# A change to a kernel

A Trainium2 kernel in Tile. Each change is traced through the code before it is run; then its result is given, and at the end why.

## The inputs

From the reference program:

~~~python
kernel_name = 'mk_gnn_preln_d2_gnn_r8_20d13c'
~~~

The reference program's inputs, by name, type and shape:

~~~text
x: float32 [1250, 512]
src: int32 [20000]
dst: int32 [20000]
L0_gnn_norm1_g: float32 [512]
L0_gnn_norm1_b: float32 [512]
L0_gnn_norm2_g: float32 [512]
L0_gnn_norm2_b: float32 [512]
L0_gnn_W_conv: float32 [512, 512]
L0_gnn_b_conv: float32 [512]
L0_gnn_Wq: float32 [512, 512]
L0_gnn_Wk: float32 [512, 512]
L0_gnn_Wv: float32 [512, 512]
L0_gnn_Wo: float32 [512, 512]
L0_gnn_proj: float32 [256, 64]
L1_gnn_eps: float32 []
L1_gnn_W1: float32 [512, 1024]
L1_gnn_b1: float32 [1024]
L1_gnn_g1: float32 [1024]
L1_gnn_be1: float32 [1024]
L1_gnn_W2: float32 [1024, 512]
L1_gnn_b2: float32 [512]
L1_gnn_g2: float32 [512]
L1_gnn_be2: float32 [512]
~~~

## The kernel

This version passes the check below. Parts that the changes do not touch are left out, as marked.

~~~python
import itertools
from contextlib import ExitStack
from types import SimpleNamespace
import concourse.bass as bass
import concourse.tile as tile
from concourse import bass_isa, mybir
from concourse.bass import ds
from concourse.masks import make_identity
from concourse._compat import with_exitstack
F32 = mybir.dt.float32
F16 = mybir.dt.float16
F32R = mybir.dt.float32r
I32 = mybir.dt.int32
I16 = mybir.dt.int16
AF = mybir.ActivationFunctionType
ALU = mybir.AluOpType
AX = mybir.AxisListType
PSUM = bass.MemoryType.PSUM
N, D, E = 1250, 512, 20000
HID = 2 * D
KD = D // 128
KH = HID // 128
TOK = 256
HEADS, DH, M = 8, 64, 256
NSPLIT = [(0, 417), (417, 417), (834, 416)]
ESPLIT = [(0, 418), (418, 416), (834, 416)]
BSPLIT = [(0, 512), (512, 512), (1024, 226)]
EPS = 1e-5
KEPS = 1e-6
S = 128
NJ = -(-N // S)
ROWS = [min(S, N - j * S) for j in range(NJ)]
NT = TOK // 128
TG = 10
NGR = N // TG
# ... lines 36 to 42 stand in the diff
TB = 50
BG = TB // TG
HN = 626
NH = HN // 2
P = 125
NB = N // P
NG, NC = 20, 8
W = 128
NW = -(-N // W)
NP = N + W
@with_exitstack
def sorted_graph(ctx: ExitStack, tc: tile.TileContext, ed, x, n1g, n1b, n2g, n2b, wconv, bconv,
                 wq, wk, wv, wo, proj, eps, w1, b1, g1, be1, w2, b2, g2, be2, out):
    nc = tc.nc
    const = ctx.enter_context(tc.tile_pool(name="const", bufs=1))
    nat = ctx.enter_context(tc.tile_pool(name="nat", bufs=1))
    tmp = ctx.enter_context(tc.tile_pool(name="tmp", bufs=2))
    ident, epsc = ed.ident, ed.epsc
    order = tc.keep_in_program_order
    def weight(w, name, pool, tag, **kw):
        k, n = w.shape[0] // 128, w.shape[1]
        t = pool.tile([128, k, n], F32, name=name, tag=tag, **kw)
        nc.sync.dma_start(t, w.rearrange("(k p) n -> p k n", p=128))
        return t
    def layernorm_relu(s, groups, d, done):
        mv = tmp.tile([S, NJ, 2], F32, name="ln_mv")
        rs = tmp.tile([S, NJ], F32, name="ln_rs")
        nb = tmp.tile([S, NJ], F32, name="ln_nb")
        nc.gpsimd.memset(mv, 1.0)
        for js in groups:
            for j in js:
                st = tmp.tile([S, 6], F32, name="ln_st")
                nc.vector.bn_stats(st[:ROWS[j]], s[:ROWS[j], j, :])
                nc.vector.bn_aggr(mv[:ROWS[j], j, :], st[:ROWS[j]])
            g = slice(js[0], js[-1] + 1)
            nc.scalar.activation(rs[:, g], mv[:, g, 1], AF.Sqrt, bias=epsc, scale=1.0)
            nc.vector.reciprocal(rs[:, g], rs[:, g])
            nc.vector.scalar_tensor_tensor(nb[:, g], mv[:, g, 0], -1.0, rs[:, g], op0=ALU.mult, op1=ALU.mult)
            for j in js:
                n = ROWS[j]
                t = d(j)
                nc.scalar.activation(t[:n], s[:n, j, :], AF.Relu, bias=nb[:n, j:j + 1], scale=rs[:n, j:j + 1])
                done(j, t)
    def halves(hi, lo, t):
        nc.scalar.copy(hi, t)
        nc.vector.tensor_tensor(lo, t, hi.bitcast(F32), ALU.subtract)
    def keep_up(n, ps):
        for _ in range(n):
            nc.tensor.matmul(ps, ed.zeros[:, :128], ed.zeros, start=True, stop=True)
    def quarters(t):
        k, n = t.shape[1] // 2, t.shape[2] // 2
        return {(i, j): t[:, j * k:(j + 1) * k, i * n:(i + 1) * n] for i in range(2) for j in range(2)}
    def affine(sb, st, g, b, shift=None):
        mv = tmp.tile([128, 2], F32, name="mv")
        r = tmp.tile([128, 2], F32, name="r")
        nc.vector.bn_aggr(mv, st.rearrange("p i s -> p (i s)"))
        nc.scalar.activation(r[:, 0:1], mv[:, 1:2], AF.Sqrt, bias=epsc, scale=1.0)
        if shift is not None:
            nc.vector.tensor_tensor(mv[:, 0:1], mv[:, 0:1], shift, ALU.add)
        nc.vector.reciprocal(r[:, 0:1], r[:, 0:1])
        nc.vector.tensor_tensor(r[:, 1:2], r[:, 0:1], negT[:, g:g + 1], ALU.mult)
        nc.vector.tensor_tensor(sb[:, 0:1], r[:, 0:1], vT[:, g:g + 1], ALU.mult)
        nc.vector.scalar_tensor_tensor(sb[:, 1:2], mv[:, 0:1], r[:, 1:2], vT[:, b:b + 1], op0=ALU.mult, op1=ALU.add)
    hT = nat.tile([128, KD, N], F32, name="hT", tag="T")
    wide = ctx.enter_context(ExitStack())
    adjp = wide.enter_context(tc.tile_pool(name="adj", bufs=1, side="right"))
    adj = adjp.tile([S, NJ, N], F32R, name="adj")
    hip = wide.enter_context(tc.tile_pool(name="hi", bufs=1, side="right"))
    x1 = hip.tile([S, NJ, D], F32, name="x1", tag="hi")
    att = wide.enter_context(ExitStack())
    ap1 = att.enter_context(tc.tile_pool(name="att", bufs=1))
    ap2 = att.enter_context(tc.tile_pool(name="att2", bufs=2))
    mm = att.enter_context(tc.tile_pool(name="mm", bufs=4, space=PSUM))
    sc = att.enter_context(tc.tile_pool(name="scores", bufs=1, space=PSUM))
    build = ExitStack()
    edge = build.enter_context(tc.tile_pool(name="edge", bufs=1, side="right"))
    ohp = build.enter_context(tc.tile_pool(name="onehot", bufs=2, side="right"))
    accp = build.enter_context(tc.tile_pool(name="acc", bufs=2, space=PSUM))
    def load_x(t, js):
        for j in js:
# ... lines 123 to 126 left out
    load_x(x1, range(NT, NJ))
    wvt = weight(wv, "v", ap2, "w", bufs=1)
    vectors = dict(n1g=n1g, n1b=n1b, n2g=n2g, n2b=n2b, bconv=bconv, b1=b1, g1=g1, be1=be1, b2=b2, g2=g2, be2=be2)
    rows = sum(v.shape[0] // 128 for v in vectors.values())
# ... lines 131 to 134 left out
    for name, v in vectors.items():
        k = v.shape[0] // 128
# ... lines 137 to 145 left out
    va = ap1.tile([128, NT, HEADS, DH + 1], F32, name="va")
    nc.gpsimd.memset(va, 1.0)
    prow, kcol = (t.rearrange("p (b q) i -> p b q i", q=BG) for t in (ed.prow, ed.kcol))
    def onehots(bt, parts=(BG,)):
        op = ohp.tile([128, BG, S, 2], F16, name="op")
        ok = ohp.tile([128, BG, NJ * TG, 2], F16, name="ok")
        q = 0
        for n in parts:
            qs = slice(q, q + n)
            for t, keys, iota in ((op, prow, ed.iop), (ok, kcol, ed.iok)):
                shape = [128, n, iota.shape[1], 2]
                i = nc.vector.tensor_tensor(t[:, qs], iota.unsqueeze(1).to_broadcast(shape),
                                            keys[:, bt, qs].unsqueeze(2).to_broadcast(shape), ALU.is_equal)
# ... lines 159 to 162 left out
    def count(bt, op, ok):
        acc = accp.tile([S, NJ, TB], F32, name="acc")
        for q in range(BG):
            for i in range(2):
                nc.tensor.matmul(acc[:, :, q * TG:(q + 1) * TG], op[:, q, :, i],
                                 ok[:, q, :, i].rearrange("p (j t) -> p j t", t=TG),
                                 start=(q == 0 and i == 0), stop=(q == BG - 1 and i == 1), skip_group_check=True)
        nc.scalar.copy(adj[:, :, bt * TB:(bt + 1) * TB], acc)
    def transposed(j, t):
# ... lines 172 to 175 left out
        nc.scalar.copy(hT[:, :, j * S:j * S + n], ps[:, :, :n])
    def nodes(js):
        layernorm_relu(x1, [js], lambda j: tmp.tile([S, D], F32, name="hn", tag="row"), transposed)
    def first_nodes():
        for j in range(NT):
            transposed(j, ed.x0[:, j, :])
    def features(wt, name):
        tT = ap1.tile([128, KD, TOK], F32, name=f"{name}T", tag="tT")
        dg = ap1.tile([128, NT, HEADS], F32, name=f"{name}_dg")
        pd = mm.tile([HEADS, TOK], F32, name="mm")
        for b in range(KD):
# ... lines 187 to 192 left out
            nc.scalar.activation(tT[:, b, :], ps, AF.Copy, scale=DH ** -0.25)
            sq = ap2.tile([128, TOK], F32, name="sq")
            nc.scalar.activation(sq, tT[:, b, :], AF.Square)
# ... lines 196 to 198 left out
        nc.scalar.copy(d8, pd)
        yield
        ps = mm.tile([128, NT, HEADS], F32, name="mm")
        for t in range(NT):
# ... lines 203 to 212 left out
    kf = ap1.tile([128, NT, HEADS, M], F32, name="kf")
    kmx = ap1.tile([128, NT, HEADS], F32, name="kmx")
    pairs = [(t, b) for t in range(NT) for b in range(KD)]
# ... lines 216 to 219 left out
    def normed(j, engine):
        n = ROWS[j]
        xn = ap2.tile([128, KD, S], F32, name="xn")
        for f in range(KD):
            src, gain, shift = hT[:, f, j * S:j * S + n], gc[:, 0, f:f + 1], gc[:, 1, f:f + 1]
            if engine is nc.scalar:
                nc.scalar.activation(xn[:, f, :n], src, AF.Identity, bias=shift, scale=gain)
# ... lines 227 to 229 left out
    def beside():
# ... lines 231 to 234 left out
        nc.scalar.copy(projT, ps)
        yield
        more = iter(range(NT, NJ))
        def node():
            for j in more:
                nodes([j])
                break
        keys = features(ed.wk, "k")
        try:
            while True:
                next(keys)
# ... lines 246 to 249 left out
        wqt = ed.wk
# ... lines 251 to 253 left out
        nc.scalar.copy(vT, ps)
# ... lines 255 to 260 left out
        for n, (t, b) in enumerate(pairs):
            ps = scores(kT, t, b)
            o = 2 * b
            nc.scalar.copy(kf[:, t, o:o + 2, :], ps)
# ... lines 265 to 268 left out
            if b == KD - 1:
                nc.scalar.copy(va[:, t, :, :DH], pv.rearrange("p (h d) -> p h d", d=DH))
# ... lines 271 to 287 left out
        nc.scalar.activation(gc[:, 0, :], gmv[:, :, 1], AF.Sqrt, bias=epsc, scale=1.0)
# ... lines 289 to 291 left out
        nc.tensor.matmul(kmall, km8.to_broadcast([HEADS, 128]), ident[:HEADS, :HEADS], start=True, stop=True)
        kb = ap1.tile([128, NT, HEADS], F32, name="kb")
        for t in range(NT):
            nc.vector.scalar_tensor_tensor(kb[:, t, :], kmall, -1.0, kdg[:, t, :], op0=ALU.mult, op1=ALU.subtract)
# ... lines 296 to 298 left out
        nc.vector.tensor_tensor(gc[:, 1, :], col["n1b"], gc[:, 1, :], ALU.subtract)
        yield
        todo = iter([(t, o) for t in range(NT) for o in range(HEADS)])
        def exponentials(n):
            for t, o in itertools.islice(todo, n):
                nc.scalar.activation(kf[:, t, o, :], kf[:, t, o, :], AF.Exp, bias=kb[:, t, o:o + 1], scale=1.0)
# ... lines 305 to 315 left out
        exponentials(NT * HEADS)
    qT = []
    rest = beside()
    rest = beside()
    nbt = N // TB
    ahead = onehots(0, (2, 3))
    next(rest)
    for bt in range(nbt):
        oh, ahead = ahead, onehots(bt + 1, (BG,) if bt else (2, 3)) if bt + 1 < nbt else None
        count(bt, *oh)
        if bt % 4 != 3:
            next(rest, None)
    for _ in rest:
# ... lines 329 to 332 left out
    hi = hip.tile([S, NJ, D], F32R, name="hi", tag="hi")
    lo = lop.tile([S, NJ, D], F32R, name="lo", tag="lo")
# ... lines 335 to 354 left out
    ao = ap1.tile([128, NT, HEADS, DH], F32, name="ao")
    qfs, qfTs = {}, {}
    def keyvalue(mb, q4):
        ps = mm.tile([128, 4, DH + 1], F32, name="mm")
        for i in range(4):
            hd = 4 * q4 + i
            for t in range(NT):
                nc.tensor.matmul(ps[:, i, :], kf[:, t, hd, mb * 128:(mb + 1) * 128], va[:, t, hd, :],
                                 start=(t == 0), stop=(t == NT - 1))
        nc.vector.tensor_copy(kv[:, mb, 4 * q4:4 * q4 + 4, :], ps)
    qT, qdg = qT
    def query(n):
# ... lines 367 to 371 left out
        nc.vector.scalar_tensor_tensor(qb, qb, -1.0, qdg[:, t, o:o + 2], op0=ALU.mult, op1=ALU.subtract)
        qf = qfs[n] = ap2.tile([128, 2, M], F32, name="qf")
        for i in range(2):
            nc.scalar.activation(qf[:, i, :], ps[:, i, :], AF.Exp, bias=qb[:, i:i + 1], scale=1.0)
        nc.vector.tensor_scalar(qf, qf, M ** -0.5, KEPS, op0=ALU.mult, op1=ALU.add)
    def turn(n):
# ... lines 378 to 382 left out
        nc.scalar.copy(qfTs[n], pT)
# ... lines 384 to 398 left out
    for i in range(len(pairs) + 2):
# ... lines 400 to 406 left out
        for j in range(2 * i + 1, min(2 * i + 3, NJ)):
# ... lines 408 to 415 left out
    for f in range(KD):
        ps = mm.tile([128, TOK], F32, name="mm")
        for t in range(NT):
            nc.tensor.transpose(ps[:, t * 128:(t + 1) * 128],
                                ao[:, t, 2 * f:2 * f + 2, :].rearrange("p h d -> p (h d)"), ident)
        nc.scalar.copy(aT[:, f, :], ps)
    for b in range(KD):
# ... lines 423 to 426 left out
        bias = col["bconv"][:, b:b + 1]
        nc.scalar.activation(end, ps[:, TOK - 1:], AF.Identity, bias=bias, scale=1.0)
        nc.vector.scalar_tensor_tensor(hT[:, b, :TOK], hT[:, b, :TOK], bias, ps, op0=ALU.add, op1=ALU.add)
        nc.scalar.activation(hT[:, b, TOK:], hT[:, b, TOK:], AF.Identity, bias=end, scale=1.0)
# ... lines 431 to 435 left out
    xs = p2.tile([S, NJ, D], F32, name="xs")
    load_x(xs, range(NJ))
    def add_rows(f):
        fs = slice(f * 128, (f + 1) * 128)
        for j0 in range(0, NJ, 4):
            js = range(j0, min(j0 + 4, NJ))
# ... lines 442 to 451 left out
    st2 = p2.tile([S, NJ, 3, 6], F32, name="st2")
# ... lines 453 to 457 left out
    for f in range(KD):
        fs = slice(f * 128, (f + 1) * 128)
        st = tmp.tile([128, 3, 6], F32, name="st")
        for i, (n0, n) in enumerate(BSPLIT if f == KD - 1 else ESPLIT):
            c = slice(n0, n0 + n)
            ps = banks.pop(0)[:, :n] if banks else mm.tile([128, n], F32, name="mm")
            for part in (hi, lo):
                if part is lo and i == 1 and f > 0:
                    add_rows(f - 1)
                for j, k in enumerate(ROWS):
                    nc.tensor.matmul(ps, part[:k, j, fs], adj[:k, j, c],
                                     start=(part is hi and j == 0), stop=(part is lo and j == NJ - 1))
# ... lines 470 to 476 left out
            if f == KD - 1 and i == 0:
                early(range(6, NJ))
# ... lines 479 to 482 left out
        if f < KD - 1:
            nc.scalar.activation(hT[:, f, :], hT[:, f, :], AF.Identity, bias=sb[:, 1:2], scale=sb[:, 0:1])
    for n0, n in ((0, 128), (128, 384), (1024, 226)):
        nc.scalar.activation(hT[:, f, n0:n0 + n], hT[:, f, n0:n0 + n], AF.Identity, bias=sb[:, 1:2], scale=sb[:, 0:1])
# ... lines 487 to 493 left out
    s1 = ed.x0
    nc.gpsimd.tensor_tensor(s1, left1[1, 0], left1[1, 1], ALU.add)
    nc.gpsimd.tensor_tensor(left1[1, 0], left1[0, 0], left1[1, 0], ALU.subtract)
    h2 = p2.tile([S, NJ, D], F32, name="h2", tag="h2")
    hi = hip.tile([S, NJ, D], F32R, name="hi", tag="hi")
    lo = lop.tile([S, NJ, D], F32R, name="lo", tag="lo")
    zT = nat.tile([128, KD, 2 * HN], F32, name="zT", tag="T")
    nc.gpsimd.memset(zT[:, :, N:], 0.0)
    mv = tmp.tile([S, NJ, 2], F32, name="ln_mv")
    rs = tmp.tile([S, NJ], F32, name="ln_rs")
    nb = tmp.tile([S, NJ], F32, name="ln_nb")
# ... lines 505 to 509 left out
    for g in groups:
# ... lines 511 to 515 left out
        if g[0] == 0 or g[-1] == NJ - 1:
# ... lines 517 to 524 left out
    def root(g):
        w = slice(g[0], g[-1] + 1)
        nc.scalar.activation(rs[:, w], mv[:, w, 1], AF.Sqrt, bias=epsc, scale=1.0)
    def lows(j):
        n = ROWS[j]
        order(nc.vector.tensor_tensor(lo[:n, j, :], h2[:n, j, :], hi[:n, j, :].bitcast(F32), ALU.subtract))
    def quick(j, meanwhile):
        d = tmp.tile([S, D], F32, name="d", tag="row")
        order(nc.vector.tensor_scalar(d, xs[:, j, :], mv[:, j, 0:1], 0.0, op0=ALU.subtract, op1=ALU.max))
        order(nc.vector.reciprocal(rs[:, j:j + 1], rs[:, j:j + 1]))
        order(nc.vector.tensor_scalar(hi[:, j, :], d, rs[:, j:j + 1], None, op0=ALU.mult))
        nc.scalar.activation(h2[:, j, :], d, AF.Copy, scale=rs[:, j:j + 1])
        meanwhile()
    def first():
# ... lines 539 to 550 left out
    quick(0, first)
    quick(1, second)
    for g, after in zip(groups[2:], groups[3:] + ((),)):
        w = slice(g[0], g[-1] + 1)
        order(nc.vector.reciprocal(rs[:, w], rs[:, w]))
        order(nc.vector.scalar_tensor_tensor(nb[:, w], mv[:, w, 0], -1.0, rs[:, w], op0=ALU.mult, op1=ALU.mult))
        for j in g:
            n = ROWS[j]
            for t in (hi, h2):
                nc.scalar.activation(t[:n, j, :], xs[:n, j, :], AF.Relu, bias=nb[:n, j:j + 1], scale=rs[:n, j:j + 1])
# ... lines 561 to 567 left out
    def turn_rows(t, ps):
# ... lines 569 to 574 left out
        nc.scalar.copy(zT[:, :, t * S:t * S + n], ps[:, :, :n])
    def add_sources(t, j, ps, parts):
        n, k = ROWS[t], ROWS[j]
        for part in parts:
            nc.tensor.matmul(ps[:n], adj[:k, j, t * S:t * S + n], part[:k, j, :],
                             start=(part is hi and j == 0), stop=(part is lo and j == NJ - 1))
    gate = tmp.tile([128, 1], F32, name="gate")
    sums = {t: mm.tile([S, D], F32, name="mm") for t in range(6)}
    for j in range(NJ):
# ... lines 584 to 586 left out
    for t in range(6, NJ):
        sums[t] = mm.tile([S, D], F32, name="mm")
        for j in range(NJ):
# ... lines 590 to 594 left out
        for j in range(3 * (t - 6), min(3 * (t - 6) + 3, NJ)):
            n = ROWS[j]
            order(nc.gpsimd.tensor_tensor(xs[:n, j, :], xs[:n, j, :], h2[:n, j, :], ALU.add))
    late = [(t, sums[t]) for t in range(NJ - 2, NJ)]
# ... lines 599 to 605 left out
    def sums_right(engine, r, t1, t2, t3):
        add(engine, t3, r[1, 1], r[1, 0], ALU.subtract)
        add(engine, t2, t3, r[0, 0], ALU.add)
        add(engine, t1, r[1, 0], r[0, 0], ALU.subtract)
    class Dense:
# ... lines 611 to 615 left out
        def multiply(self, p, ks=None, halves=(0, 1)):
            left, right = self.ops[p]
            n = left.shape[1]
            banks, m = self.B if p in (2, 3, 5) else self.A, self.m
            for i in halves:
                for k in range(n) if ks is None else ks:
# ... lines 622 to 629 left out
        def keep(self, p, i):
            t = self.kept[p] = p4.tile([128, 2, NH], F32, name="kept", bufs=4)
            for c in range(2):
                nc.scalar.activation(t[:, c, :], self.A[c], AF.Identity, bias=self.part(i, 0, c)[1], scale=1.0)
# ... lines 634 to 642 left out
        def after(self, p, direct=False):
# ... lines 644 to 654 left out
            elif p == 4:
                for c in range(2):
                    o, b, st, _ = self.part(1, 0, c)
                    nc.scalar.activation(o, self.A[c], AF.Identity, bias=b, scale=1.0)
# ... lines 659 to 672 left out
    add(nc.gpsimd, s2, s1, left1[0, 0], ALU.subtract)
    add(nc.gpsimd, s4, left1[0, 1], s2, ALU.subtract)
# ... lines 675 to 679 left out
    def relu(d, i):
        f, sb = d.norm(i, "g1", "be1")
        nc.scalar.activation(hid[:, f, :], hid[:, f, :], AF.Relu, bias=sb[:, 1:2], scale=sb[:, 0:1])
    sw = None
    later = []
    for m0 in (0, 2):
        d = {c: Dense(ops1, m, KH // 2, hid, "b1") for c, m in zip("ab", (m0, m0 + 1))}
        for p, c in ((1, "a"), (2, "a"), (1, "b"), (2, "b"), (6, "a"), (6, "b"), (5, "a"), (5, "b"), (7, "a"), (7, "b"),
# ... lines 688 to 690 left out
            if late and p == 2:
# ... lines 692 to 694 left out
                add(nc.vector, tz[:, 2], r[0, 1], tz[:, 0], ALU.subtract)
            if p == 4:
                relu(d[c], 1)
            if m0 and (p, c) == (4, "b"):
                sw = p4.tile([128, 3, KH // 2, D // 2], F32, name="sw", tag="tz")
                add(nc.vector, sw[:, 0], left2[1, 0], left2[1, 1], ALU.add)
                add(nc.vector, sw[:, 1], sw[:, 0], left2[0, 0], ALU.subtract)
# ... lines 702 to 709 left out
    add(nc.vector, left2[1, 0], left2[0, 0], left2[1, 0], ALU.subtract)
    add(nc.vector, sw[:, 2], left2[0, 1], sw[:, 1], ALU.subtract)
    def apply(o, sb):
        for i, (n0, n) in enumerate(BSPLIT):
            c = o[:, n0:n0 + n]
            if i == 1:
                nc.scalar.activation(c, c, AF.Identity, bias=sb[:, 1:2], scale=sb[:, 0:1])
# ... lines 717 to 747 left out
    for ks in (ready, [KH // 2 - 1]):
        for d in (a, b):
            for p in (1, 2):
                d.multiply(p, ks)
            if ks != ready:
                d.after(1)
                d.after(2)
    for k in range(KH // 2):
        add(nc.vector, rh[0, 1][:, k, :], rh[0, 1][:, k, :], th[:, 0, k, :], ALU.subtract)
# ... lines 757 to 766 left out
    b.after(4, direct=True)
# ... lines 768 to 777 left out
def any_graph(ctx: ExitStack, tc: tile.TileContext, ed, x, src, dst, n1g, n1b, n2g, n2b, wconv, bconv,
             wq, wk, wv, wo, proj, eps, w1, b1, g1, be1, w2, b2, g2, be2, out):
    nc = tc.nc
    const = ctx.enter_context(tc.tile_pool(name="const", bufs=1))
    nat = ctx.enter_context(tc.tile_pool(name="nat", bufs=1))
    tmp = ctx.enter_context(tc.tile_pool(name="tmp", bufs=2))
# ... lines 784 to 786 left out
    ones = const.tile([128, 128], F32)
    nc.vector.memset(ones, 1.0)
    epsc = const.tile([128, 1], F32)
    nc.vector.memset(epsc, EPS)
    def row(v, name, pool=const):
        t = pool.tile([P, v.shape[0]], F32, name=name)
        nc.sync.dma_start(t, bass.AP(tensor=v.tensor, offset=v.offset, ap=[[0, P], [1, v.shape[0]]]))
        return t
    def weight(w, name, pool, tag):
        k, n = w.shape[0] // 128, w.shape[1]
# ... lines 797 to 799 left out
    def shared(w):
        nc.sync.dma_start(ed.wk, w.rearrange("(k p) n -> p k n", p=128))
        return ed.wk
    def layernorm_relu(s, d):
        st = tmp.tile([P, NB, 6], F32, name="ln_st")
        mv = tmp.tile([P, NB, 2], F32, name="ln_mv")
        rs = tmp.tile([P, NB], F32, name="ln_rs")
        for j in range(NB):
            nc.vector.bn_stats(st[:, j, :], s[:, j, :])
            nc.vector.bn_aggr(mv[:, j, :], st[:, j, :])
            nc.scalar.activation(rs[:, j:j + 1], mv[:, j, 1:2], AF.Sqrt, bias=epsc[:P], scale=1.0)
            nc.vector.reciprocal(rs[:, j:j + 1], rs[:, j:j + 1])
            nc.vector.tensor_scalar(d[:, j, :], s[:, j, :], mv[:, j, 0:1], rs[:, j:j + 1],
                                    op0=ALU.subtract, op1=ALU.mult)
            nc.scalar.activation(d[:, j, :], d[:, j, :], AF.Relu)
    def batchnorm_stats(t, g, in_place):
        mu = stat.tile([P, D], F32, name="stat")
        for j in range(NB):
            nc.tensor.matmul(mu, ones[:P, :P], t[:, j, :], start=(j == 0), stop=(j == NB - 1))
        nc.scalar.activation(mu, mu, AF.Copy, scale=1.0 / N)
        s = stat.tile([P, D], F32, name="stat")
        for j in range(NB):
            c = t[:, j, :] if in_place else tmp.tile([P, D], F32, name="c", tag="row")
            nc.vector.tensor_tensor(c, t[:, j, :], mu, ALU.subtract)
            sq = tmp.tile([P, D], F32, name="sq")
            nc.scalar.activation(sq, c, AF.Square)
            nc.tensor.matmul(s, ones[:P, :P], sq, start=(j == 0), stop=(j == NB - 1))
        sd = tmp.tile([P, D], F32, name="bn_sd", bufs=1)
        nc.scalar.activation(sd, s, AF.Sqrt, bias=epsc[:P], scale=1.0 / N)
# ... lines 829 to 839 left out
    edge = p1.enter_context(tc.tile_pool(name="edge", bufs=1))
    ohp = p1.enter_context(tc.tile_pool(name="onehot", bufs=3))
    mm = p1.enter_context(tc.tile_pool(name="mm", bufs=3, space=PSUM))
    iot = edge.tile([P, N], F16, name="iot")
    ends = edge.tile([P, 2, NG, NC], F32, name="ends")
    table = edge.tile([P, NW, NG, 2, NC], F16, name="table")
    base = edge.tile([1, NW * NG], I32, name="base")
    last = edge.tile([1, 1], I32, name="last")
    with tc.tile_pool(name="prep", bufs=1) as prep:
        raw = []
        for v, name in ((dst, "dst"), (src, "src")):
            t = prep.tile([NG, NC * P], I32, name=f"{name}_i")
            nc.sync.dma_start(t, v.rearrange("(g e) -> g e", g=NG))
            raw.append(t)
        for j in range(NB):
            nc.sync.dma_start(xs[:, j, :], x[j * P:(j + 1) * P, :])
        nc.gpsimd.iota(iot, pattern=[[1, N]], base=0, channel_multiplier=0,
                       allow_small_or_imprecise_dtypes=True)
        woff = prep.tile([P, NW, NG], F32, name="woff")
        nc.gpsimd.iota(woff, pattern=[[W, NW], [0, NG]], base=0, channel_multiplier=0,
# ... lines 860 to 862 left out
        for t, name in zip(raw, ("dst", "src")):
# ... lines 864 to 879 left out
        nc.tensor.matmul(ps, ones[:NG, :P], diag, start=True, stop=True)
# ... lines 881 to 883 left out
        nc.vector.tensor_tensor(win, woff, lim[:, 0:1, :].to_broadcast([P, NW, NG]), ALU.add)
        nc.vector.tensor_scalar(win, win, float(N), None, op0=ALU.min)
        nc.vector.tensor_copy(base, win[0:1].rearrange("p w g -> p (w g)"))
        nc.vector.tensor_copy(ends[:, 0], cols[1])
        for w in range(NW):
            nc.vector.tensor_tensor(table[:, w, :, 1, :], cols[0],
                                    win[:, w, :].unsqueeze(2).to_broadcast([P, NG, NC]), ALU.subtract)
# ... lines 891 to 893 left out
        nc.vector.tensor_tensor(span, lim[0:1, 1, :], lim[0:1, 0, :], ALU.subtract)
        widest = prep.tile([1, 1], F32, name="widest")
        nc.vector.tensor_reduce(widest, span, AX.X, ALU.max)
        extra = prep.tile([1, 1], I32, name="extra")
        nc.vector.tensor_copy(extra, widest)
        nc.vector.tensor_scalar(extra, extra, W.bit_length() - 1, None, op0=ALU.logical_shift_right)
        nc.vector.tensor_scalar(last, extra, float(NG), float(NG), op0=ALU.mult, op1=ALU.add)
    def count_edges(accp, s, d, b):
        acc = accp.tile([P, 12 * W], F32, name="acc")
        for k in range(NC):
            oh = ohp.tile([P, N + W], F16, name="oh")
            nc.vector.tensor_scalar(oh[:, :N], iot, s[:, k:k + 1], None, op0=ALU.is_equal)
            nc.vector.tensor_scalar(oh[:, N:], iot[:, :W], d[:, k:k + 1], None, op0=ALU.is_equal)
            for j in range(NB):
                nc.tensor.matmul(acc[:, j * W:(j + 1) * W], oh[:, j * P:(j + 1) * P], oh[:, N:],
# ... lines 909 to 911 left out
        nc.vector.tensor_tensor(a, acc[:, :NB * W].rearrange("p (j w) -> p j w", w=W), a, ALU.add)
    layernorm_relu(xs, h)
    with tc.tile_pool(name="acc", bufs=1, space=PSUM) as accp:
        for g in range(NG):
            b = nc.vector.value_load(base[0:1, g:g + 1], min_val=0, max_val=N)
# ... lines 917 to 922 left out
    NT = TOK // 128
    hT = ap1.tile([128, KD, TOK], F32, name="hT")
    for f in range(KD):
# ... lines 926 to 929 left out
        nc.scalar.copy(hT[:, f, :], ps)
# ... lines 931 to 937 left out
    nc.scalar.copy(projT, ps)
# ... lines 939 to 944 left out
    def features(w, name):
        wt = shared(w)
        tT = ap1.tile([128, KD, TOK], F32, name=f"{name}T", tag="tT")
        dg = ap1.tile([128, NT, HEADS], F32, name=f"{name}_dg")
        for b in range(KD):
# ... lines 950 to 953 left out
            nc.scalar.activation(tT[:, b, :], ps, AF.Copy, scale=DH ** -0.25)
        ps = mm.tile([128, NT, KD, 2], F32, name="mm")
        for b in range(KD):
            sq = ap2.tile([128, TOK], F32, name="sq")
            nc.scalar.activation(sq, tT[:, b, :], AF.Square)
            for t in range(NT):
                nc.tensor.matmul(ps[:, t, b, :], sq[:, t * 128:(t + 1) * 128], half, start=True, stop=True)
        for t in range(NT):
# ... lines 962 to 970 left out
    kdg, kscores = features(wk, "k")
    kf = ap1.tile([128, NT, HEADS, M], F32, name="kf")
    kmx = ap1.tile([128, NT, HEADS], F32, name="kmx")
    for t in range(NT):
        for a in range(2):
            for bb in range(2):
                ps = kscores(t, a, bb)
                o = a * KD + 2 * bb
                nc.scalar.copy(kf[:, t, o:o + 2, :], ps)
# ... lines 980 to 984 left out
    kb = ap1.tile([128, NT, HEADS], F32, name="kb")
    for t in range(NT):
        nc.vector.scalar_tensor_tensor(kb[:, t, :], kmall, -1.0, kdg[:, t, :], op0=ALU.mult, op1=ALU.subtract)
        for o in range(HEADS):
            nc.scalar.activation(kf[:, t, o, :], kf[:, t, o, :], AF.Exp, bias=kb[:, t, o:o + 1], scale=1.0)
        nc.vector.tensor_scalar(kf[:, t], kf[:, t], M ** -0.5, KEPS, op0=ALU.mult, op1=ALU.add)
    wt = shared(wv)
    va = ap1.tile([128, NT, HEADS, DH + 1], F32, name="va")
    nc.gpsimd.memset(va, 1.0)
    for t in range(NT):
# ... lines 995 to 998 left out
        nc.scalar.copy(va[:, t, :, :DH], ps.rearrange("p (h d) -> p h d", d=DH))
    kv = ap1.tile([128, 2, HEADS, DH + 1], F32, name="kv")
    for mb in range(2):
        for q4 in range(2):
            ps = mm.tile([128, 4, DH + 1], F32, name="mm")
            for i in range(4):
                hd = 4 * q4 + i
                for t in range(NT):
                    nc.tensor.matmul(ps[:, i, :], kf[:, t, at(hd), mb * 128:(mb + 1) * 128], va[:, t, hd, :],
                                     start=(t == 0), stop=(t == NT - 1))
            nc.vector.tensor_copy(kv[:, mb, 4 * q4:4 * q4 + 4, :], ps)
    qdg, qscores = features(wq, "q")
    ao = ap1.tile([128, NT, HEADS, DH], F32, name="ao")
    for t in range(NT):
        for a in range(2):
            for bb in range(2):
# ... lines 1015 to 1018 left out
                nc.vector.scalar_tensor_tensor(qb, qb, -1.0, qdg[:, t, o:o + 2], op0=ALU.mult, op1=ALU.subtract)
                qf = ap2.tile([128, 2, M], F32, name="qf")
                for i in range(2):
                    nc.scalar.activation(qf[:, i, :], ps[:, i, :], AF.Exp, bias=qb[:, i:i + 1], scale=1.0)
# ... lines 1023 to 1028 left out
                nc.scalar.copy(qT, pT)
# ... lines 1030 to 1042 left out
    LAST = TOK - 1
    aT = ap1.tile([128, KD, LAST + P], F32, name="aT")
    for f in range(KD):
        ps = mm.tile([128, TOK], F32, name="mm")
        for t in range(NT):
            nc.tensor.transpose(ps[:, t * 128:(t + 1) * 128],
                                ao[:, t, 2 * f:2 * f + 2, :].rearrange("p h d -> p (h d)"), ident)
        nc.scalar.copy(aT[:, f, :TOK], ps)
        nc.vector.tensor_copy(aT[:, f, TOK:], aT[:, f, LAST:TOK].to_broadcast([128, P - 1]))
    mixed = -(-TOK // P)
    for j in range(mixed + 1):
        c = j * P if j < mixed else LAST
# ... lines 1055 to 1057 left out
        nc.scalar.copy(ha[:, j, :], ps)
# ... lines 1059 to 1061 left out
    with tc.tile_pool(name="acc2", bufs=1, space=PSUM) as accp, tc.For_i(NG, todo, 1) as i:
        e = edge.tile([P, 1, 2, NC], F32, name="e")
        nc.vector.tensor_copy(e, pairs[:, ds(i, 1)])
        b = nc.vector.value_load(base[0:1, ds(i, 1)], min_val=0, max_val=N)
# ... lines 1066 to 1075 left out
    for j in range(NB):
        nc.vector.tensor_tensor(xn[:, j, :], h[:, j, :], mu, ALU.subtract)
# ... lines 1078 to 1085 left out
    for n0, n in NSPLIT:
        ps = mm.tile([128, n], F32, name="mm")
        nc.tensor.matmul(ps, ones[:P, :], deg[:, n0:n0 + n], start=True, stop=True)
# ... lines 1089 to 1099 left out
    gather(xn, lambda ps, f, c: nc.vector.tensor_tensor(agg[:, f, c], ps, rdeg[:, c], ALU.mult))
    for j in range(NB):
        ps = mm.tile([P, D], F32, name="mm")
        for f in range(KD):
            nc.tensor.matmul(ps, agg[:, f, j * P:(j + 1) * P], wct[:, f, :], start=(f == 0), stop=(f == KD - 1))
        t = tmp.tile([P, D], F32, name="t", tag="row")
        nc.vector.tensor_tensor(t, ps, bcr, ALU.add)
        nc.vector.scalar_tensor_tensor(h[:, j, :], t, 0.0, h[:, j, :], op0=ALU.max, op1=ALU.add)
    mu, gain = batchnorm_stats(h, g2r, in_place=True)
    for j in range(NB):
        nc.vector.tensor_tensor(h[:, j, :], h[:, j, :], gain, ALU.mult)
        nc.gpsimd.tensor_tensor(xs[:, j, :], xs[:, j, :], h[:, j, :], ALU.add)
    conv.close()
    e1 = tmp.tile([P, 1], F32, name="e1")
    nc.sync.dma_start(e1, bass.AP(tensor=eps.tensor, offset=eps.offset, ap=[[0, P], [1, 1]]))
    nc.vector.tensor_scalar(e1, e1, 1.0, None, op0=ALU.add)
    for j in range(NB):
        a = adj[:, j, j * P:(j + 1) * P]
        nc.vector.scalar_tensor_tensor(a, ident[:P, :P], e1, a, op0=ALU.mult, op1=ALU.add)
    h2 = p2.tile([P, NB, D], F32, name="h2", tag="nat")
    layernorm_relu(xs, h2)
    zT = p2.tile([128, KD, N], F32, name="zT", tag="trT")
    gather(h2, lambda ps, f, c: nc.scalar.copy(zT[:, f, c], ps))
    for j in range(NB):
        nc.gpsimd.tensor_tensor(xs[:, j, :], xs[:, j, :], h2[:, j, :], ALU.add)
    wide.close()
    p3 = ctx.enter_context(tc.tile_pool(name="p3", bufs=1))
    w2t = weight(w2, "w2", p3, "w2")
    b2r, g2r, e2r = row(b2, "b2v", p3), row(g2, "g2v", p3), row(be2, "e2v", p3)
    vec = p3.tile([3 * KH, 128], F32, name="vec")
    for i, v in enumerate((b1, g1, be1)):
        nc.sync.dma_start(vec[i * KH:(i + 1) * KH, :], v.rearrange("(m p) -> m p", p=128))
    ps = mm.tile([128, 3 * KH], F32, name="mm")
    nc.tensor.transpose(ps, vec, ident[:3 * KH, :3 * KH])
    vT = p3.tile([128, 3, KH], F32, name="vT")
    nc.vector.tensor_copy(vT, ps.rearrange("p (i m) -> p i m", i=3))
    hid = p3.tile([128, KH, N], F32, name="hid")
    for m in range(KH):
        st = tmp.tile([128, len(NSPLIT), 6], F32, name="st")
        for i, (n0, n) in enumerate(NSPLIT):
            ps = mm.tile([128, n], F32, name="mm")
            for k in range(KD):
                nc.tensor.matmul(ps, w1t[:, k, m * 128:(m + 1) * 128], zT[:, k, n0:n0 + n],
                                 start=(k == 0), stop=(k == KD - 1))
            nc.scalar.activation(hid[:, m, n0:n0 + n], ps, AF.Identity, bias=vT[:, 0, m:m + 1], scale=1.0)
            nc.vector.bn_stats(st[:, i, :], hid[:, m, n0:n0 + n])
        mv = tmp.tile([128, 2], F32, name="mv")
        nc.vector.bn_aggr(mv, st.rearrange("p i s -> p (i s)"))
        s = tmp.tile([128, 1], F32, name="s")
        nc.scalar.activation(s, mv[:, 1:2], AF.Sqrt, bias=epsc, scale=1.0)
        nc.vector.reciprocal(s, s)
        nc.vector.tensor_tensor(s, s, vT[:, 1, m:m + 1], ALU.mult)
        nc.vector.tensor_scalar(hid[:, m, :], hid[:, m, :], mv[:, 0:1], s, op0=ALU.subtract, op1=ALU.mult)
        nc.scalar.activation(hid[:, m, :], hid[:, m, :], AF.Relu, bias=vT[:, 2, m:m + 1], scale=1.0)
    o = p2.tile([P, NB, D], F32, name="o", tag="nat")
    for j in range(NB):
        ps = mm.tile([P, D], F32, name="mm")
        for m in range(KH):
            nc.tensor.matmul(ps, hid[:, m, j * P:(j + 1) * P], w2t[:, m, :], start=(m == 0), stop=(m == KH - 1))
        nc.vector.tensor_tensor(o[:, j, :], ps, b2r, ALU.add)
    mu, gain = batchnorm_stats(o, g2r, in_place=True)
    for j in range(NB):
        nc.vector.tensor_tensor(o[:, j, :], o[:, j, :], gain, ALU.mult)
        nc.gpsimd.tensor_tensor(o[:, j, :], o[:, j, :], e2r, ALU.add)
        nc.vector.scalar_tensor_tensor(xs[:, j, :], o[:, j, :], 0.0, xs[:, j, :], op0=ALU.max, op1=ALU.add)
        nc.sync.dma_start(out[j * P:(j + 1) * P, :], xs[:, j, :])
@with_exitstack
def tile_gnn(ctx: ExitStack, tc: tile.TileContext, x, src, dst, *rest):
    nc = tc.nc
    pre = ctx.enter_context(tc.tile_pool(name="pre", bufs=1))
    ed = SimpleNamespace()
    order = tc.keep_in_program_order
    ed.ident = pre.tile([128, 128], F32, name="ident")
    ed.iop = pre.tile([128, S, 2], F16, name="iop")
    ed.iok = pre.tile([128, NJ * TG, 2], I16, name="iok")
    ed.prow = pre.tile([128, NGR, 2], F16, name="prow")
    ed.kcol = pre.tile([128, NGR, 2], I16, name="kcol")
    ed.x0 = pre.tile([S, NT, D], F32, name="x0")
    ed.wk = pre.tile([128, KD, D], F32, name="wk")
    ed.epsc = pre.tile([128, 1], F32, name="epsc")
# ... lines 1180 to 1217 stand in the diff
        order(nc.vector.memset(ed.zeros, 0.0))
        idle = rawp.tile([128, 512], F32, name="idle")
        def keep_up(n):
            for _ in range(n):
                order(nc.tensor.matmul(idle, ed.zeros[:, :128], ed.zeros, start=True, stop=True))
# ... lines 1223 to 1255 stand in the diff
        for i, (t, kind) in enumerate(parts):
# ... lines 1257 to 1278 stand in the diff
        order(nc.scalar.activation(rs[:, 1:2], mv[:, 1:2], AF.Sqrt, bias=ed.epsc, scale=1.0))
        for j in range(NT):
            r = rs[:, j:j + 1]
            order(nc.vector.reciprocal(r, r))
            if j:
                order(nc.vector.scalar_tensor_tensor(nb[:, 1:2], mv[:, 0:1], -1.0, r, op0=ALU.mult, op1=ALU.mult))
# ... lines 1285 to 1293 stand in the diff
    with arms.Else():
        any_graph(tc, ed, x, src, dst, *rest)
_INS = ['x', 'src', 'dst', 'L0_gnn_norm1_g', 'L0_gnn_norm1_b', 'L0_gnn_norm2_g', 'L0_gnn_norm2_b',
        'L0_gnn_W_conv', 'L0_gnn_b_conv', 'L0_gnn_Wq', 'L0_gnn_Wk', 'L0_gnn_Wv', 'L0_gnn_Wo', 'L0_gnn_proj',
        'L1_gnn_eps', 'L1_gnn_W1', 'L1_gnn_b1', 'L1_gnn_g1', 'L1_gnn_be1', 'L1_gnn_W2', 'L1_gnn_b2',
        'L1_gnn_g2', 'L1_gnn_be2']
_OUTS = [((N, D), 'float32')]
def kernel(**inputs):
    import numpy as _np
    import concourse.bacc as _bacc
    import concourse.tile as _tile
    from concourse import mybir as _mybir
    from concourse.bass_utils import run_bass_kernel_spmd as _run
    nc = _bacc.Bacc("TRN2", target_bir_lowering=False, num_devices=1)
    arrays, args = {}, []
    for name in _INS:
        a = _np.ascontiguousarray(inputs[name])
        arrays[f"in_{name}_dram"] = a
        args.append(nc.dram_tensor(f"in_{name}_dram", a.shape, _mybir.dt.from_np(a.dtype), kind="ExternalInput").ap())
    for i, (shape, dtype) in enumerate(_OUTS):
        dt = _mybir.dt.from_np(_np.dtype(dtype))
        args.append(nc.dram_tensor(f"out_{i}_dram", shape, dt, kind="ExternalOutput").ap())
    with _tile.TileContext(nc) as tc:
        tile_gnn(tc, *args)
    r = _run(nc, [arrays], core_ids=[0])
    got = tuple(r.results[0][f"out_{i}_dram"] for i in range(len(_OUTS)))
    return got[0]
~~~

## The check

Each version is built for the chip and then run in the instruction-level simulator with its race detector on. The run must end, and the outputs must be finite and agree with the reference within bounds. A version can fail by a data race, a semaphore race, a deadlock, NaN or inf, wrong values, a read of memory that it has not written, or a refusal by the build. The simulator fills memory that was never written with NaN and refuses most reads of bytes that still belong to an earlier tile. Tile gives a tile its slot at its first write; tiles of one tag take their slots in the order in which the code first writes them, while other ready work may be reordered; a deadlock over slots is found when the kernel is built.

## Change 1, to the kernel above

~~~diff
--- before.py
+++ after.py
@@ -36,7 +36,8 @@
 SLOT = 256
 STEP = 16
 RB = 10
-KP = E // (STEP * RB) - 1
+KS = E // (STEP * RB)
+KP = KS - 1
 SPAN = STEP * (RB - 1) + SLOT
 LAST = (E - SLOT) // STEP
 JK = 1280
@@ -1180,38 +1181,40 @@
     ed.zeros = pre.tile([128, 512], F16, name="zeros")
     bad = pre.tile([1, 1], I32, name="bad")
     with tc.tile_pool(name="raw", bufs=1) as raw, tc.tile_pool(name="rawp", bufs=1, space=PSUM) as rawp:
-        kd, ks = (raw.tile([KP, SPAN], I32, name=name) for name in ("kd", "ks"))
+        kd, ks = (raw.tile([KS, SPAN], I32, name=name) for name in ("kd", "ks"))
         few = E - (KP - 1) * STEP * RB
         def edges(queue, t, v, p0, p1, c0, c1):
             at = bass.AP(tensor=v.tensor, offset=v.offset + p0 * STEP * RB + c0, ap=[[STEP * RB, p1 - p0], [1, c1 - c0]])
             order(queue.dma_start(t[p0:p1, c0:c1], at))
         edges(nc.sync, kd, dst, 0, 96, 0, SPAN)
         edges(nc.scalar, kd, dst, 96, KP, 0, few)
-        order(nc.vector.memset(kd[96:, few:], 0))
-        order(nc.vector.memset(ks[96:, few:], 0))
+        order(nc.vector.memset(kd[96:KP, few:], 0))
+        order(nc.vector.memset(ks[96:KP, few:], 0))
+        edges(nc.scalar, kd, dst, KP, KS, 0, STEP * RB)
         edges(nc.scalar, kd, dst, 96, KP - 1, few, SPAN)
         edges(nc.sync, ks, src, 0, 96, 0, SPAN)
         edges(nc.sync, ks, src, 96, KP, 0, few)
         edges(nc.sync, ks, src, 96, KP - 1, few, SPAN)
         for j in range(NT):
             order(nc.sync.dma_start(ed.x0[:, j, :], x[j * S:(j + 1) * S, :]))
-        wk = rest[6]
+        wk = rest[7]
         order(nc.sync.dma_start(ed.wk, wk.rearrange("(k p) n -> p k n", p=128)))
         def iota(t, pattern, step=0, base=0):
             order(nc.gpsimd.iota(t, pattern=pattern, base=base, channel_multiplier=step,
                                  allow_small_or_imprecise_dtypes=True))
-        first = raw.tile([KP, NGR + 1, RB], F16, name="first")
-        iota(first, [[TG, NGR + 1], [0, RB]])
-        ones, more = (raw.tile([KP, 128], F16, name=name) for name in ("ones", "more"))
-        order(nc.gpsimd.memset(ones, 1.0))
-        order(nc.gpsimd.affine_select(out=more, in_=ones, pattern=[[0, 128]], compare_op=ALU.is_ge,
-                                      fill=float(E // STEP - KP * RB), base=KP - 2, channel_multiplier=-1))
-        start = raw.tile([KP, RB, NGR], F16, name="start")
-        iota(start, [[1, RB], [0, NGR]], step=RB)
+        ones = raw.tile([KS, 128], F16, name="ones")
+        one = raw.tile([KP, 1], F32, name="one")
+        zero = raw.tile([S, 1], F32, name="zero")
+        first = raw.tile([KS, NGR + 1], F16, name="first")
+        iota(first, [[TG, NGR + 1]])
+        for t, v in ((ones, 1.0), (one, 1.0), (zero, 0.0)):
+            order(nc.gpsimd.memset(t, v))
+        start = raw.tile([KP, RB, 2], F16, name="start")
+        iota(start, [[1, RB], [0, 2]], step=RB)
+        iota(ed.iok, [[JK, NJ], [1, TG], [0, 2]])
+        iota(ed.iop, [[1, S], [0, 2]])
         lead = raw.tile([128, NGR], F32, name="lead")
         iota(lead, [[TG, NGR]])
-        iota(ed.iop, [[1, S], [0, 2]])
-        iota(ed.iok, [[JK, NJ], [1, TG], [0, 2]])
         order(nc.gpsimd.memset(ed.ident, 0.0))
         make_identity(nc, ed.ident, nomemset=True)
         order(nc.vector.memset(ed.epsc, EPS))
@@ -1223,33 +1226,40 @@
         keep_up(6)
         root = raw.tile([128, 1], F32, name="root")
         order(nc.scalar.activation(root, ed.epsc, AF.Sqrt))
-        sample = raw.tile([KP, RB], F16, name="sample")
-        order(nc.vector.tensor_copy(sample, kd[:, STEP - 1:STEP * RB:STEP]))
-        less = raw.tile([KP, NGR + 1, RB], F16, name="less")
-        order(nc.vector.tensor_tensor(less, sample.unsqueeze(1).to_broadcast([KP, NGR + 1, RB]), first, ALU.is_lt))
+        def compared(t, x, y, op):
+            k, n = t.shape[0], t.shape[2] // 2
+            shape = [k, RB, n, 2]
+            order(nc.vector.tensor_tensor(t.rearrange("p b (n i) -> p b n i", i=2),
+                                          x.unsqueeze(2).to_broadcast(shape),
+                                          y.rearrange("p (n i) -> p n i", i=2).unsqueeze(1).to_broadcast(shape), op))
+        sample = raw.tile([KS, RB, 2], F16, name="sample")
+        order(nc.vector.tensor_copy(sample, kd[:, STEP - 1:STEP * RB:STEP].unsqueeze(2).to_broadcast([KS, RB, 2])))
+        less = raw.tile([KS, RB, NGR + 1], F16, name="less")
+        compared(less, sample, first, ALU.is_lt)
         cnt = rawp.tile([128, NGR + 1], F32, name="cnt")
         for b in range(RB):
-            order(nc.tensor.matmul(cnt, more if b == RB - 1 else ones, less[:, :, b],
-                                   start=(b == 0), stop=(b == RB - 1)))
+            order(nc.tensor.matmul(cnt, ones, less[:, b, :], start=(b == 0), stop=(b == RB - 1)))
         kd16, pk, jk = (raw.tile([KP, SPAN], F16, name=name) for name in ("kd16", "pk", "jk"))
-        order(nc.scalar.copy(kd16, kd))
+        order(nc.scalar.copy(kd16, kd[:KP]))
         out = raw.tile([KP, few - 1], F16, name="out")
         wrong = raw.tile([KP, 1], F32, name="wrong")
         order(nc.vector.tensor_tensor(out, kd16[:, :few - 1], kd16[:, 1:few], ALU.is_gt))
+        pi, ji = (raw.tile([KP, SPAN], I32, name=name) for name in ("pi", "ji"))
+        order(nc.vector.tensor_scalar(pi, ks[:KP], S - 1, None, op0=ALU.bitwise_and))
+        order(nc.scalar.copy(pk, pi))
+        begin = raw.tile([KP, NGR + 1], F16, name="begin")
+        order(nc.vector.tensor_scalar(begin, cnt[:KP], float(LAST), None, op0=ALU.min))
+        pick = raw.tile([KP, RB, NGR + 1], F16, name="pick")
+        compared(pick, start, begin, ALU.is_equal)
+        order(nc.vector.tensor_scalar(ji, ks[:KP], 7, None, op0=ALU.logical_shift_right))
         order(nc.vector.tensor_reduce(wrong, out, AX.X, ALU.max))
         wps = rawp.tile([1, 1], F32, name="wps")
-        one = raw.tile([KP, 1], F32, name="one")
-        order(nc.gpsimd.memset(one, 1.0))
-        order(nc.tensor.matmul(wps, wrong, one, start=True, stop=True))
         keep_up(4)
-        pi, ji = (raw.tile([KP, SPAN], I32, name=name) for name in ("pi", "ji"))
-        order(nc.vector.tensor_scalar(pi, ks, S - 1, None, op0=ALU.bitwise_and))
-        order(nc.scalar.copy(pk, pi))
-        begin = raw.tile([KP, NGR], F16, name="begin")
-        order(nc.vector.tensor_scalar(begin, cnt[:KP, :NGR], float(LAST), None, op0=ALU.min))
-        pick = raw.tile([KP, RB, NGR], F16, name="pick")
-        order(nc.vector.tensor_tensor(pick, begin.unsqueeze(1).to_broadcast([KP, RB, NGR]), start, ALU.is_equal))
-        order(nc.vector.tensor_scalar(ji, ks, 7, None, op0=ALU.logical_shift_right))
+        junk = raw.tile([S, D], F32, name="junk")
+        acc, rs, nb = (raw.tile([S, NT], F32, name=name) for name in ("acc", "rs", "nb"))
+        def total(func, bias, scale, i):
+            order(nc.scalar.activation(junk, ed.x0[:, 0, :], func, bias=bias, scale=scale, accum_out=acc[:, i:i + 1]))
+        total(AF.Identity, zero, -1.0 / D, 0)
         order(nc.scalar.activation(jk, ji, AF.Copy, scale=float(JK)))
         keys = rawp.tile([128, 2, 2, NGR], F32, name="keys")
         parts = ((kd16, 0), (pk, 1), (jk, 0))
@@ -1257,22 +1267,19 @@
             for h in range(2):
                 for b in range(RB):
                     c = STEP * b + 128 * h
-                    order(nc.tensor.matmul(keys[:, kind, h, :], t[:, c:c + 128], pick[:, b, :],
+                    order(nc.tensor.matmul(keys[:, kind, h, :], t[:, c:c + 128], pick[:, b, :NGR],
                                            start=(i == h == b == 0), stop=(t is jk and h == 1 and b == RB - 1),
                                            skip_group_check=True))
+            if i == 0:
+                order(nc.tensor.matmul(wps, wrong, one, start=True, stop=True))
         far = raw.tile([1, NGR], F32, name="far")
         most = raw.tile([1, 1], F32, name="most")
-        order(nc.vector.tensor_tensor(far, cnt[0:1, 1:], begin[0:1, :], ALU.subtract))
+        order(nc.vector.tensor_tensor(far, cnt[0:1, 1:], begin[0:1, :NGR], ALU.subtract))
         order(nc.vector.tensor_reduce(most, far, AX.X, ALU.max))
         order(nc.vector.scalar_tensor_tensor(bad, most, SLOT // STEP - 0.5, wps, op0=ALU.is_ge, op1=ALU.max))
-        junk = raw.tile([S, D], F32, name="junk")
-        acc, rs, nb = (raw.tile([S, NT], F32, name=name) for name in ("acc", "rs", "nb"))
         st = raw.tile([S, 6], F32, name="st")
         mv = raw.tile([S, 2], F32, name="mv")
-        zero = raw.tile([S, 1], F32, name="zero")
-        order(nc.gpsimd.memset(zero, 0.0))
-        for func, bias, scale, i in ((AF.Identity, zero, -1.0 / D, 0), (AF.Square, acc[:, 0:1], 1.0, 1)):
-            order(nc.scalar.activation(junk, ed.x0[:, 0, :], func, bias=bias, scale=scale, accum_out=acc[:, i:i + 1]))
+        total(AF.Square, acc[:, 0:1], 1.0, 1)
         order(nc.scalar.activation(rs[:, 0:1], acc[:, 1:2], AF.Sqrt, bias=ed.epsc, scale=1.0 / D))
         order(nc.vector.bn_stats(st, ed.x0[:, 1, :]))
         order(nc.vector.bn_aggr(mv, st))
@@ -1285,9 +1292,9 @@
             else:
                 order(nc.vector.tensor_tensor(nb[:, 0:1], acc[:, 0:1], r, ALU.mult))
             order(nc.scalar.activation(ed.x0[:, j, :], ed.x0[:, j, :], AF.Relu, bias=nb[:, j:j + 1], scale=r))
-        order(nc.scalar.copy(ed.prow, keys[:, 1].rearrange("p h g -> p g h")))
         order(nc.vector.tensor_tensor(ed.kcol, keys[:, 0].rearrange("p h g -> p g h"),
                                       lead.unsqueeze(2).to_broadcast([128, NGR, 2]), ALU.subtract))
+        order(nc.vector.tensor_copy(ed.prow, keys[:, 1].rearrange("p h g -> p g h")))
     v = nc.values_load(bad[0:1, 0:1], min_val=0, max_val=KP)
     with tc.If(v == 0) as arms:
         sorted_graph(tc, ed, x, *rest)
~~~

### Trace

**Step 1. The diff, hunk by hunk.**
- Constants: `KS = E // (STEP * RB)` is added and `KP = KS - 1` keeps its value.
- Loads: `kd` and `ks` gain one row. The memsets are bounded to `96:KP`, and one more scalar-queue DMA fills row KP of `kd`.
- `wk = rest[7]` replaces `rest[6]`.
- `more` and its affine_select go. `ones`, `first` and `start` change shape; `one` and `zero` are set earlier; the `iok` and `iop` iotas move.
- Compares: the helper `compared` is added, with new layouts for `sample`, `less`, `begin` and `pick`. `cnt` uses `ones` for every b.
- Reorders: `pi`, `ji`, the `wrong` reduction, the `wps` matmul, `junk`/`acc` and the first accumulating activation all move.
- `prow` moves from ScalarE to VectorE, after `kcol`.

**Step 2. Sizes and DMA bounds.** STEP*RB = 160, so KS = 125 and KP = 124. SPAN = 144 + 256 = 400, few = 20000 - 123*160 = 320, and LAST = 19744/16 = 1234. NGR = 125.
- Rows 0..95 end at 95*160 + 400 = 15600.
- Rows 96..123 with 320 columns end at 123*160 + 320 = 20000.
- Rows 96..122 with columns 320..399 end at 122*160 + 400 = 19920.
- New row 124: 124*160 + 160 = 20000.

Everything lies inside E.

**Step 3. Are bytes read that nothing wrote?** `kd[124, 160:400]` and all of `ks[124]` are never filled. The readers of `kd` are `kd[:, STEP - 1:STEP * RB:STEP]`, columns 15, 31, ..., 159, which row 124 has, and `nc.scalar.copy(kd16, kd[:KP])`, which stops at row 123. `ks` is read only as `ks[:KP]`, twice. Row 123, columns 320..399, comes from the memsets. No unwritten byte is read. The memset starts at partition 96 as before, and the new DMA shares no bytes with it.

**Step 4. Is `rest[7]` the key weight?** After x, src and dst the list is norm1_g 0, norm1_b 1, norm2_g 2, norm2_b 3, W_conv 4, b_conv 5, Wq 6, Wk 7. So `rest[7]` is Wk, which agrees with `keys = features(ed.wk, "k")`; the old index named Wq. How `wqt = ed.wk` is refilled stands in lines left out. In `any_graph`, `shared(w)` reloads `ed.wk` before each use.

**Step 5. Do the shapes in `compared` agree?** For `less` [125, 10, 126], n = 63 and the shape is [125, 10, 63, 2]. `sample` [125, 10, 2] becomes [125, 10, 1, 2] and is broadcast. `first` [125, 126] becomes [125, 1, 63, 2] and is broadcast. For `pick` [124, 10, 126], `start` is [124, 10, 2] and `begin` is [124, 126]. 126 is even, so no column is dropped. Each operand has three free dims, which is what a three-pattern VectorE tensor_tensor holds. The operand order still gives sample < first and start == begin.

Fp16 values: `first` reaches 1250, `start` 123*10 + 9 = 1239 and samples 1249, all integers below 2048 and exact.

**Step 6. Matmul operands.** `cnt` [128, 126] takes `ones` [125, 128] and `less[:, b, :]` [125, 126], with start at b = 0 and stop at b = 9. `keys` takes `pick[:, b, :NGR]`, 125 columns, with 124 rows on both sides. For b = 9, h = 1 the slice is columns 272..399, inside SPAN. `begin` is at most 1234 and `start` reaches 1239, so every group still finds one (row, b).

**Step 7. Does the new count change the branch?** Column 125 compares every sample with 1250. All 1250 samples are below it, so `cnt[0, 125]` = 1250. `begin[0, 124]` is at most 1234. Hence the last entry of `far` is at least 16, and the test is `most >= SLOT // STEP - 0.5`, that is 15.5. So `bad` is at least 1 for every input.

The removed form gave 9*124 + 123 + 10 = 1249, hence 15 in that entry when `begin` was 1234, which passed the test. The new version therefore never takes `sorted_graph` and always runs `arms.Else()`.

**Step 8. Is that a wrong result?** `any_graph(tc, ed, x, src, dst, *rest)` receives the raw edges and weights. It loads x into `xs`, dst and src again, and Wk, Wq and Wv through `shared`. It builds adjacency from windows with `base`, and `For_i(NG, todo, 1)` covers wider spans, so sorted or unsorted edges are both served. It does not depend on `prow`, `kcol` or the normalized `ed.x0` in any printed line. Many of its lines are left out, but the diff does not alter them. The loss is time, not values. Its build is needed in both versions, since both arms are traced. `bad` lies in 1..124, within `max_val=KP`.

**Step 9. The moved `wps` matmul.** It now stands after the twenty kd16 matmuls, inside the open `keys` group, with `start=True`. The PSUM page of the Trainium skill says such a start clears written bits over its own 2 KiB bank only. `wps` and `keys` are separate tiles of a bufs=1 PSUM pool, padded to a bank each, and `keys` takes 4*125*4 = 2000 bytes. The `keys` bits survive, so pk still overwrites and jk still adds. `wrong` is reduced before it, and `one` is memset on GpSimd before it. The only reader of `wps`, the `bad` line, comes later.

**Step 10. Can the fixed orders form a cycle?**
- VectorE: sample, less, out, pi, begin, pick, ji, wrong.
- ScalarE: kd16, pk, total 0, jk.
- TensorE: cnt, keep_up, keys with wps after part 0.

Each dependency points backwards in program order: `begin` needs `cnt`, `pk` needs `pi`, `jk` needs `ji`, and total 0 needs x0 and `zero`. No new tile shares a slot, so no cycle arises.

**Step 11. Accumulating activation and evacuation.** `zero` is written by GpSimd before `total(AF.Identity, zero, ...)`. The Square pass reads `acc[:, 0:1]`, written by the earlier activation, and Tile tracks that edge. `junk` is rewritten by the same engine. `prow` becomes a VectorE `tensor_copy` from PSUM into SBUF fp16, one PSUM input, legal. `kcol` reads the same bank on the same engine, so no pair of engines meets there.

**Step 12. Space.** `first` drops from 2520 to 252 bytes, `start` from 2500 to 40, and `more` disappears; `less` stays at 2520 and `sample` grows by 20. The pool shrinks.

**Step 13. Weighing.** The main finding is that `far` reaches 16 for the last group, so the fast branch is dead. That costs speed and sends the run to the general path, whose result should still agree. The riskiest new access is row 124 of `kd`, closed by the sample slice ending at column 159 and by `kd[:KP]`. The remaining risk is the general path's unseen lines. The forecast is a pass.

Verdict before the run: it passes the check (chance of passing: 86 in 100).

### Result

The version passed the check.

## Why change 1 passed

A near version read memory that it had not written, or went out of bounds:

~~~text
RuntimeError: Attempt to read data for sbuf tensor jk_134 (id: 29) accessed memory that's uninitialized
~~~

From that version to this one:

~~~diff
--- before.py
+++ after.py
@@ -1256,4 +1256,10 @@
         wps = rawp.tile([1, 1], F32, name="wps")
         keep_up(4)
+        junk = raw.tile([S, D], F32, name="junk")
+        acc, rs, nb = (raw.tile([S, NT], F32, name=name) for name in ("acc", "rs", "nb"))
+        def total(func, bias, scale, i):
+            order(nc.scalar.activation(junk, ed.x0[:, 0, :], func, bias=bias, scale=scale, accum_out=acc[:, i:i + 1]))
+        total(AF.Identity, zero, -1.0 / D, 0)
+        order(nc.scalar.activation(jk, ji, AF.Copy, scale=float(JK)))
         keys = rawp.tile([128, 2, 2, NGR], F32, name="keys")
         parts = ((kd16, 0), (pk, 1), (jk, 0))
@@ -1272,12 +1278,7 @@
         order(nc.vector.tensor_reduce(most, far, AX.X, ALU.max))
         order(nc.vector.scalar_tensor_tensor(bad, most, SLOT // STEP - 0.5, wps, op0=ALU.is_ge, op1=ALU.max))
-        junk = raw.tile([S, D], F32, name="junk")
-        acc, rs, nb = (raw.tile([S, NT], F32, name=name) for name in ("acc", "rs", "nb"))
         st = raw.tile([S, 6], F32, name="st")
         mv = raw.tile([S, 2], F32, name="mv")
-        for func, bias, scale, i in ((AF.Identity, zero, -1.0 / D, 0), (AF.Square, acc[:, 0:1], 1.0, 1)):
-            if i:
-                order(nc.scalar.activation(jk, ji, AF.Copy, scale=float(JK)))
-            order(nc.scalar.activation(junk, ed.x0[:, 0, :], func, bias=bias, scale=scale, accum_out=acc[:, i:i + 1]))
+        total(AF.Square, acc[:, 0:1], 1.0, 1)
         order(nc.scalar.activation(rs[:, 0:1], acc[:, 1:2], AF.Sqrt, bias=ed.epsc, scale=1.0 / D))
         order(nc.vector.bn_stats(st, ed.x0[:, 1, :]))
~~~

The easiest place to break was the write of `jk`. The change moves the first accumulating activation to just above it, and `parts = ((kd16, 0), (pk, 1), (jk, 0))` makes the last twenty `keys` matmuls read `t[:, c:c + 128]` from `jk`.

Tile takes read-after-write dependencies from the code as it is traced, so a writer must be written above its reader. Here `order(nc.scalar.activation(jk, ji, AF.Copy, scale=float(JK)))` stands after `ji` is computed and before `keys` is even allocated. It fills all of [KP, SPAN], and the widest slice ends at 144 + 256 = 400 = SPAN.

The near version issued that line only under `if i:` in a loop placed after the `keys` matmuls and after `bad`. Its message names `jk_134` as uninitialized. The message does not name the reader; likely it is the first `jk` matmul. `order` does not repair the wrong sequence.

The other new risk, row KP of `kd`, is filled only in columns 0 to 159. It is closed by the sample slice, whose last column is 159, and by `kd[:KP]`; `ks` is read only as `ks[:KP]`.

The rule comes from the code's order, Tile's tracing and the message.

On a chip. No chip run of this version is shown, and a pass in the simulator leaves that open.

The trace in hindsight. Steps 2, 3, 5, 6 and 9 closed the new row, the shapes and the PSUM start. Step 10 listed "kd16, pk, total 0, jk" but never set `jk` against its matmul reader, the place where the near version broke; step 13 ranked row 124 instead. So the reasons are partial.

Step 7 recounts correctly: 1250 - 1234 = 16, and 16 >= 15.5, so `bad` is at least 1. The pass agrees with that but does not show which arm ran; no run isolates it. Step 8 rested on left-out lines of `any_graph`; the pass supports its values in the simulator only. The fast arm's numbers, with `rest[7]` in place, stay unsettled.

To carry over. When activations are regrouped or moved around a loop of matmuls, check for every tile in the loop's operand list that its writer stands above the loop in the code, since Tile derives the dependency from that order.
